# Moving the masked spread of the transposed row maxima (`maxima_T`) from the scalar engine's stream to the vector engine's, in the layer-0 attention pipeline

A Trainium2 kernel in raw Bass, reviewed for correctness before it was run.

## The reference

~~~python
import numpy as np
import jax
import jax.numpy as jnp
def _softmax(x, axis=-1):
    return jax.nn.softmax(x, axis=axis)
def _gelu(x):
    return jax.nn.gelu(x, approximate=True)
def _silu(x):
    return jax.nn.silu(x)
def _sigmoid(x):
    return jax.nn.sigmoid(x)
def _layernorm(x, axis=-1, eps=1e-05):
    m = jnp.mean(x, axis=axis, keepdims=True)
    v = jnp.var(x, axis=axis, keepdims=True)
    return (x - m) / jnp.sqrt(v + eps)
def _scatter_add(tgt, idx, src, axis=0):
    return tgt.at[idx].add(src)
def _segment_sum(src, seg, n):
    return jax.ops.segment_sum(src, seg, n)
kernel_name = 'mk_xattn_seq_d2_seqx_r4_de43a6'
def setup_inputs(seed: int=0):
    np.random.seed(seed)
    _w = jnp.asarray
    def _rec_inputs():
        import jax
        import jax.numpy as jnp
        _rk = jax.random.key(seed)
        x = -0.0002928 + 1 * jax.random.normal(jax.random.fold_in(_rk, 1), (16, 128, 256), jnp.float32)
        _lenS = 128 - jax.random.randint(jax.random.fold_in(_rk, 7), (16,), 0, max(1, 128 // 4) + 1, jnp.int32)
        _lenS2 = 128 - jax.random.randint(jax.random.fold_in(_rk, 8), (16,), 0, max(1, 128 // 4) + 1, jnp.int32)
        _ctx_768P = jax.random.normal(jax.random.fold_in(_rk, 11), (16, 16, 192), jnp.float32)
        _ctx_768c = jax.random.dirichlet(jax.random.fold_in(_rk, 511), 0.3 * jnp.ones((16,), jnp.float32), (16, 128))
        _ctx_768t = jnp.einsum('bsk,bkd->bsd', _ctx_768c, _ctx_768P)
        _ctx_768t = _ctx_768t * jax.lax.rsqrt(jnp.mean(jnp.square(_ctx_768t)) + 1e-12) * 0.953939
        ctx_768 = 2.09791e-05 + 1.00001 * (_ctx_768t + 0.3 * jax.random.normal(jax.random.fold_in(_rk, 611), (16, 128, 192), jnp.float32))
        return (x, ctx_768)
    x, ctx_768 = _rec_inputs()
    def _L0_xattn_setup():
        import jax, jax.numpy as jnp
        import numpy as np
        DIM1, DIM2, H = (256, 192, 16)
        HID = 4 * DIM1
        EPS = 1e-05
        def layernorm(x, w, b):
            mu = jnp.mean(x, axis=-1, keepdims=True)
            var = jnp.mean((x - mu) ** 2, axis=-1, keepdims=True)
            return (x - mu) * jax.lax.rsqrt(var + EPS) * w + b
        key = jax.random.key(seed)
        ks = jax.random.split(key, 12)
        s1 = 1.0 / np.sqrt(DIM1)
        s2 = 1.0 / np.sqrt(DIM2)
        sh = 1.0 / np.sqrt(HID)
        return {'x': jax.random.normal(ks[0], (4, 256, DIM1), jnp.float32), 'y': jax.random.normal(ks[1], (4, 256, DIM2), jnp.float32), 'ln1_w': jnp.ones((DIM1,), jnp.float32), 'ln1_b': jnp.zeros((DIM1,), jnp.float32), 'ln2_w': jnp.ones((DIM2,), jnp.float32), 'ln2_b': jnp.zeros((DIM2,), jnp.float32), 'ln3_w': jnp.ones((DIM1,), jnp.float32), 'ln3_b': jnp.zeros((DIM1,), jnp.float32), 'Wq': jax.random.uniform(ks[2], (DIM1, DIM1), jnp.float32, -s1, s1), 'Wkv': jax.random.uniform(ks[3], (DIM2, 2 * DIM1), jnp.float32, -s2, s2), 'Wproj': jax.random.uniform(ks[4], (DIM1, DIM1), jnp.float32, -s1, s1), 'bproj': jnp.zeros((DIM1,), jnp.float32), 'W1': jax.random.uniform(ks[5], (DIM1, HID), jnp.float32, -s1, s1), 'b1': jnp.zeros((HID,), jnp.float32), 'W2': jax.random.uniform(ks[6], (HID, DIM1), jnp.float32, -sh, sh), 'b2': jnp.zeros((DIM1,), jnp.float32)}
    _L0_xattn_all = _L0_xattn_setup()
    _L0_xattn_in = {k: v for k, v in _L0_xattn_all.items() if k in ('ln1_w', 'ln1_b', 'ln2_w', 'ln2_b', 'ln3_w', 'ln3_b', 'Wq', 'Wkv', 'Wproj', 'bproj', 'W1', 'b1', 'W2', 'b2')}
    del _L0_xattn_all
    def _L1_xattn_setup():
        import jax, jax.numpy as jnp
        import numpy as np
        EPS_RMS = 1e-05
        EPS_L2 = 1e-12
        MAX_SEQ_LEN = 1024
        D_Q, D_KV, N_HEADS = (256, 192, 16)
        HEAD_DIM = D_Q // N_HEADS
        def _rope_tables(head_dim, max_len):
            inv_freq = 1.0 / 10000.0 ** (np.arange(0, head_dim, 2, dtype=np.float32) / head_dim)
            t = np.arange(max_len, dtype=np.float32)
            freqs = np.einsum('i,j->ij', t, inv_freq)
            emb = np.concatenate([freqs, freqs], axis=-1)
            return (jnp.asarray(np.cos(emb)), jnp.asarray(np.sin(emb)))
        def _rotate(x, cos, sin):
            T = x.shape[1]
            c = cos[:T][None, :, None, :]
            s = sin[:T][None, :, None, :]
            x1, x2 = jnp.split(x, 2, axis=-1)
            return x * c + jnp.concatenate([-x2, x1], axis=-1) * s
        key = jax.random.key(seed)
        ks = jax.random.split(key, 6)
        B, T_dec, T_enc = (4, 128, 512)
        x = jax.random.normal(ks[0], (B, T_dec, D_Q), dtype=jnp.float32)
        encoder_out = jax.random.normal(ks[1], (B, T_enc, D_KV), dtype=jnp.float32)
        sq = 1.0 / np.sqrt(D_Q)
        skv = 1.0 / np.sqrt(D_KV)
        norm_w = jnp.ones((D_Q,), dtype=jnp.float32)
        wq = jax.random.normal(ks[2], (D_Q, D_Q), dtype=jnp.float32) * sq
        wkv = jax.random.normal(ks[3], (D_KV, 2 * D_Q), dtype=jnp.float32) * skv
        wout = jax.random.normal(ks[4], (D_Q, D_Q), dtype=jnp.float32) * sq
        return {'x': x, 'encoder_out': encoder_out, 'norm_w': norm_w, 'wq': wq, 'wkv': wkv, 'wout': wout}
    _L1_xattn_all = _L1_xattn_setup()
    _L1_xattn_in = {k: v for k, v in _L1_xattn_all.items() if k in ('norm_w', 'wq', 'wkv', 'wout')}
    del _L1_xattn_all
    return {'x': x, 'ctx_768': ctx_768, 'L0_xattn_ln1_w': _L0_xattn_in['ln1_w'], 'L0_xattn_ln1_b': _L0_xattn_in['ln1_b'], 'L0_xattn_ln2_w': _L0_xattn_in['ln2_w'], 'L0_xattn_ln2_b': _L0_xattn_in['ln2_b'], 'L0_xattn_ln3_w': _L0_xattn_in['ln3_w'], 'L0_xattn_ln3_b': _L0_xattn_in['ln3_b'], 'L0_xattn_Wq': _L0_xattn_in['Wq'], 'L0_xattn_Wkv': _L0_xattn_in['Wkv'], 'L0_xattn_Wproj': _L0_xattn_in['Wproj'], 'L0_xattn_bproj': _L0_xattn_in['bproj'], 'L0_xattn_W1': _L0_xattn_in['W1'], 'L0_xattn_b1': _L0_xattn_in['b1'], 'L0_xattn_W2': _L0_xattn_in['W2'], 'L0_xattn_b2': _L0_xattn_in['b2'], 'L1_xattn_norm_w': _L1_xattn_in['norm_w'], 'L1_xattn_wq': _L1_xattn_in['wq'], 'L1_xattn_wkv': _L1_xattn_in['wkv'], 'L1_xattn_wout': _L1_xattn_in['wout']}
def reference(x, ctx_768, L0_xattn_ln1_w, L0_xattn_ln1_b, L0_xattn_ln2_w, L0_xattn_ln2_b, L0_xattn_ln3_w, L0_xattn_ln3_b, L0_xattn_Wq, L0_xattn_Wkv, L0_xattn_Wproj, L0_xattn_bproj, L0_xattn_W1, L0_xattn_b1, L0_xattn_W2, L0_xattn_b2, L1_xattn_norm_w, L1_xattn_wq, L1_xattn_wkv, L1_xattn_wout):
    import jax
    import jax.numpy as jnp
    def _L0_xattn_ref(x, y, ln1_w, ln1_b, ln2_w, ln2_b, ln3_w, ln3_b, Wq, Wkv, Wproj, bproj, W1, b1, W2, b2):
        import jax, jax.numpy as jnp
        import numpy as np
        DIM1, DIM2, H = (256, 192, 16)
        HID = 4 * DIM1
        EPS = 1e-05
        def layernorm(x, w, b):
            mu = jnp.mean(x, axis=-1, keepdims=True)
            var = jnp.mean((x - mu) ** 2, axis=-1, keepdims=True)
            return (x - mu) * jax.lax.rsqrt(var + EPS) * w + b
        B, N1, C1 = x.shape
        hd = C1 // H
        scale = hd ** (-0.5)
        xn = layernorm(x, ln1_w, ln1_b)
        yn = layernorm(y, ln2_w, ln2_b)
        q = (xn @ Wq).reshape(B, N1, H, hd).transpose(0, 2, 1, 3)
        kv = (yn @ Wkv).reshape(B, y.shape[1], 2, H, hd)
        k = kv[:, :, 0].transpose(0, 2, 1, 3)
        v = kv[:, :, 1].transpose(0, 2, 1, 3)
        attn = jax.nn.softmax(jnp.einsum('bhqd,bhkd->bhqk', q, k) * scale, axis=-1)
        o = jnp.einsum('bhqk,bhkd->bhqd', attn, v).transpose(0, 2, 1, 3).reshape(B, N1, C1)
        x = x + (o @ Wproj + bproj)
        h = jax.nn.gelu(layernorm(x, ln3_w, ln3_b) @ W1 + b1, approximate=False)
        x = x + (h @ W2 + b2)
        return x
    def _L1_xattn_ref(x, encoder_out, norm_w, wq, wkv, wout):
        import jax, jax.numpy as jnp
        import numpy as np
        EPS_RMS = 1e-05
        EPS_L2 = 1e-12
        MAX_SEQ_LEN = 1024
        D_Q, D_KV, N_HEADS = (256, 192, 16)
        HEAD_DIM = D_Q // N_HEADS
        def _rope_tables(head_dim, max_len):
            inv_freq = 1.0 / 10000.0 ** (np.arange(0, head_dim, 2, dtype=np.float32) / head_dim)
            t = np.arange(max_len, dtype=np.float32)
            freqs = np.einsum('i,j->ij', t, inv_freq)
            emb = np.concatenate([freqs, freqs], axis=-1)
            return (jnp.asarray(np.cos(emb)), jnp.asarray(np.sin(emb)))
        def _rotate(x, cos, sin):
            T = x.shape[1]
            c = cos[:T][None, :, None, :]
            s = sin[:T][None, :, None, :]
            x1, x2 = jnp.split(x, 2, axis=-1)
            return x * c + jnp.concatenate([-x2, x1], axis=-1) * s
        B, T_dec, _ = x.shape
        T_enc = encoder_out.shape[1]
        cos, sin = _rope_tables(HEAD_DIM, MAX_SEQ_LEN)
        residual = x
        xn = x * jax.lax.rsqrt(jnp.mean(x * x, axis=-1, keepdims=True) + EPS_RMS) * norm_w
        q = (xn @ wq).reshape(B, T_dec, N_HEADS, HEAD_DIM)
        kv = (encoder_out @ wkv).reshape(B, T_enc, 2, N_HEADS, HEAD_DIM)
        k, v = (kv[:, :, 0], kv[:, :, 1])
        q = _rotate(q, cos, sin)
        k = _rotate(k, cos, sin)
        q = q / jnp.maximum(jnp.linalg.norm(q, axis=-1, keepdims=True), EPS_L2)
        k = k / jnp.maximum(jnp.linalg.norm(k, axis=-1, keepdims=True), EPS_L2)
        scale = jnp.sqrt(jnp.float32(HEAD_DIM))
        logits = jnp.einsum('bqhd,bkhd->bhqk', q, k) * scale
        attn = jax.nn.softmax(logits, axis=-1)
        out = jnp.einsum('bhqk,bkhd->bqhd', attn, v).reshape(B, T_dec, D_Q)
        return residual + out @ wout
    x = _L0_xattn_ref(x, ctx_768, L0_xattn_ln1_w, L0_xattn_ln1_b, L0_xattn_ln2_w, L0_xattn_ln2_b, L0_xattn_ln3_w, L0_xattn_ln3_b, L0_xattn_Wq, L0_xattn_Wkv, L0_xattn_Wproj, L0_xattn_bproj, L0_xattn_W1, L0_xattn_b1, L0_xattn_W2, L0_xattn_b2)
    x = _L1_xattn_ref(x, ctx_768, L1_xattn_norm_w, L1_xattn_wq, L1_xattn_wkv, L1_xattn_wout)
    return x
_drawn_inputs = setup_inputs
def setup_inputs(seed=0):
    import zlib
    import numpy as np
    out = dict(_drawn_inputs(seed))
    spreads = {'L0_xattn_ln1_w': (1.0, 0.6),
     'L0_xattn_ln1_b': (0.0, 0.8),
     'L0_xattn_ln2_w': (1.0, 0.6),
     'L0_xattn_ln2_b': (0.0, 0.1),
     'L0_xattn_ln3_w': (1.0, 0.2),
     'L0_xattn_ln3_b': (0.0, 0.432),
     'L0_xattn_bproj': (0.0, 0.1),
     'L0_xattn_b1': (0.0, 0.294),
     'L0_xattn_b2': (0.0, 0.1),
     'L1_xattn_norm_w': (1.0, 0.6)}
    factors = {'L0_xattn_Wq': 3.159}
    for name, (base, spread) in spreads.items():
        noise = np.random.default_rng([zlib.crc32(name.encode()), seed]).standard_normal(out[name].shape)
        drawn = base * np.exp(spread * noise) if base else spread * noise
        out[name] = jnp.asarray(drawn.astype(out[name].dtype))
    for name, factor in factors.items():
        out[name] = (out[name] * factor).astype(out[name].dtype)
    return out
~~~

## The kernel before

This version passed the check below.

Parts that the change does not touch are left out, as marked.

~~~python
import concourse.bass as bass
from concourse import mybir
from contextlib import ExitStack
fp32 = mybir.dt.float32
fp32r = mybir.dt.float32r
ALU = mybir.AluOpType
ACT = mybir.ActivationFunctionType
AX = mybir.AxisListType
NB, TOK, C1, C2, H = 16, 128, 256, 192, 16
HD = C1 // H
HID = 4 * C1
KT = C1 // 128
C2B = C2 - 128
NG = 4
GH = H // NG
MH = 128 // HD
VW = HD + 1
HM = HID // 128
NP = NB // 2
EPS = 1e-5
EPS_L2 = 1e-12
STEPS_A = NB + 6
RING = 3
AHEAD = 4
WARM_EARLY, WARM_LATE = 14, 26
LOADED = 16
HI_LO = ((0, 0), (0, 1), (1, 0))
QUARTERS = 4
def ok(tile):
    return 0 <= tile < NB
def wait(eng, sem, count):
# ... lines 32 to 35 left out
def build(nc, x, ctx, ln1_w, ln1_b, ln2_w, ln2_b, ln3_w, ln3_b, Wq, Wkv, Wproj, bproj, W1, b1, W2, b2,
          norm_w, wq, wkv, wout, ctx_T, rope, halves, picks, out):
    es = ExitStack()
    with es:
        def sb(name, *shape, dtype=fp32):
            return es.enter_context(nc.sbuf_tensor(name, list(shape), dtype))
        def ps(name):
            return es.enter_context(nc.psum_tensor(name, [128, 512], fp32))
        def sem(name):
            return es.enter_context(nc.semaphore(name))
# ... lines 46 to 50 left out
        PT = sb("PT", 128, NG, 512)
# ... lines 52 to 55 left out
        row_max = sb("row_max", 128, H)
        picks_t = sb("picks_t", 128, GH)
        stats = sb("stats", 128, 2, 12)
        wait_carrier = sb("wait_carrier", 128, 1)
# ... lines 60 to 70 left out
        wout_r = sb("wout_r", 128, 2, KT, C1, dtype=fp32r)
        ctxT_r = sb("ctxT_r", 128, 2, 2, 2 * TOK, dtype=fp32r)
        onT_r = sb("onT_r", 128, 2, KT, TOK, dtype=fp32r)
        norm_cols = sb("norm_cols", 128, KT)
        ln3_rows = sb("ln3_rows", 128, 2, C1)
# ... lines 76 to 81 left out
        W2_hi, W2_lo = (sb(n, 128, HM, C1, dtype=fp32r) for n in ("W2_hi", "W2_lo"))
        lnT_hi, lnT_lo = (sb(n, 128, KT, 2 * TOK, dtype=fp32r) for n in ("lnT_hi", "lnT_lo"))
        hT_hi, hT_lo = (sb(n, 128, HM, 2 * TOK, dtype=fp32r) for n in ("hT_hi", "hT_lo"))
        hT = W1_s[:, :, :].rearrange("p k (m n) -> p (k m) n", n=2 * TOK)
        b_xn = sb("b_xn", 128, 2, C1)
        b_stats_t, b_mean_var = sb("b_stats_t", 128, 2, 6), sb("b_mean_var", 128, 2, 2)
# ... lines 88 to 94 left out
        with first:
            def sb_a(name, *shape, dtype=fp32):
                return first.enter_context(nc.sbuf_tensor(name, list(shape), dtype))
            masked = sb_a("masked", 128, RING, 2, 4, 2, TOK, dtype=fp32r)
            qkT_r = sb_a("qkT_r", 128, RING, 2, 4, TOK, dtype=fp32r)
            xn = sb_a("xn", 128, 2, C1)
            yn = sb_a("yn", 128, 2, 2 * 128)
            inT = sb_a("inT", 128, 2, 4, TOK)
            vals = sb_a("vals", 128, 2, H, VW)
            max_cols = sb_a("max_cols", 128, 2, QUARTERS, 32)
            max_rows = sb_a("max_rows", 128, GH, TOK, dtype=fp32r)
            ones_r = sb_a("ones_r", 128, TOK, dtype=fp32r)
            ln1_rows = sb_a("ln1_rows", 128, 2, C1)
            ln2_rows = sb_a("ln2_rows", 128, 2, C2)
# ... lines 109 to 111 left out
        one_row = vals[0:1, :, :, :].rearrange("p j h w -> p (j h w)")[:, 0:128]
        keysT = sb("keysT", 128, KT, NB * TOK)
        vals_c = sb("vals_c", 128, NB, H, VW)
        masked_q = sb("masked_q", 128, 2, KT, 2, 2 * TOK)
        x_r = sb("x_r", 128, 2, KT, 2 * TOK, dtype=fp32r)
        rot_q = sb("rot_q", 128, 2, 512)
        rot_q_sin, sq_q = sb("rot_q_sin", 128, 512), sb("sq_q", 128, 512)
        banks_s = es.enter_context(nc.psum_tensor("banks_s", [128, 4, 512], fp32))
# ... lines 120 to 138 left out
        A = att_sems("a")
        C = {k: sem(f"c_{k}") for k in ("v_ready", "scores", "exped", "av", "oT_ready", "o_back", "recip", "on_ready",
                                        "on_transposed", "onT_ready", "proj_mm", "res_ready")}
        a_centred, a_qk_hi, a_qk_lo, a_masked_hi, a_masked_lo = (
            sem(f"a_{k}") for k in ("centred", "qk_hi", "qk_lo", "masked_hi", "masked_lo"))
        a_maxed, a_max_hi, a_max_lo, a_max_turned, a_maxT, a_shifted = (
            sem(f"a_{k}") for k in ("maxed", "max_hi", "max_lo", "max_turned", "maxT", "shifted"))
        c_onT_lo, c_stored, ctx_padded, ones_c_ready = (sem(k) for k in ("c_onT_lo", "c_stored", "ctx_padded", "ones_c_ready"))
# ... lines 147 to 160 left out
        def heads(ap, n=H):
            return ap.rearrange("p (h d) -> p h d", h=n)
        def each(col, n, width):
            return col.unsqueeze(2).broadcast_to([128, n, width])
        def quad(q):
            return slice(32 * q, 32 * q + 32)
# ... lines 167 to 172 left out
        def of_pair(p):
            return slice(2 * TOK * p, 2 * TOK * p + 2 * TOK)
        def in_pair(j, n):
            return slice(n * j, n * j + n)
# ... lines 177 to 181 left out
        def _(sp):
# ... lines 183 to 190 left out
            sp.dma_start(halves_t[:, :], halves).then_inc(halves_loaded, LOADED)
            sp.dma_start(picks_t[:, :], picks).then_inc(halves_loaded, LOADED)
            load_in(2, 2, in_loaded)
            sp.dma_start(bproj_row[:, :], bproj.unsqueeze(0).broadcast_to([128, C1])).then_inc(bproj_loaded, LOADED)
            load_in(3, 3, in_loaded)
            sp.dma_start(W1_s[:, :, :], W1.rearrange("(t p) n -> p t n", p=128)).then_inc(w1_loaded, LOADED)
            for n, w in enumerate((ln3_w, ln3_b)):
                sp.dma_start(ln3_rows[:, n, :], w.unsqueeze(0).broadcast_to([128, C1])).then_inc(w_b1_loaded, LOADED)
            sp.dma_start(norm_cols[:, :], norm_w.rearrange("(t p) -> p t", p=128), allow_slow_non_contiguous=True).then_inc(w_b1_loaded, LOADED)
            sp.dma_start(b1_cols[:, :], b1.rearrange("(t p) -> p t", p=128), allow_slow_non_contiguous=True).then_inc(w_b1_loaded, LOADED)
            for t in range(AHEAD, NB):
                sp.wait_ge(A["norm_done"], 2 * (t - AHEAD) + 2)
                load_in(t, t % AHEAD, in_loaded)
                if t == AHEAD:
                    sp.dma_start(Wproj_s[:, :, :], Wproj.rearrange("(t p) n -> p t n", p=128)).then_inc(w_out_loaded, LOADED)
                    sp.dma_start(b2_row[:, :], b2.unsqueeze(0).broadcast_to([128, C1])).then_inc(w_out_loaded, LOADED)
                elif t == AHEAD + 2:
                    sp.dma_start(W2_s[:, :, :], W2.rearrange("(t p) n -> p t n", p=128)).then_inc(w_mlp_loaded, LOADED)
# ... lines 209 to 229 left out
        def _(pool):
# ... lines 231 to 238 left out
            def inverse_std(t):
                if ok(t):
                    j = t % 2
                    pool.wait_ge(A["stats_ready"], 2 * t + 2)
# ... lines 243 to 247 left out
            def residual_bias(t):
                if ok(t):
                    pool.wait_ge(a_centred, 2 * t + 1)
                    if t == 0:
# ... lines 252 to 254 left out
            def masked_lo(t):
                if ok(t):
                    r = t % RING
                    pool.wait_ge(a_qk_lo, t + 1)
                    wait(pool, a_shifted, t - 2)
                    for half in range(2):
                        ones = halves_t[:, half:half + 1].unsqueeze(2).broadcast_to([128, 4, TOK])
                        nc.gpsimd.tensor_tensor(masked[:, r, 1, :, half, :], qkT_r[:, r, 1, :, :].bitcast(fp32), ones, ALU.mult)\
                            .then_inc(a_masked_lo, 1)
            def step_a(s):
# ... lines 265 to 396 left out
            keys_norms(7)
            queries_norms(4)
            queries_norms(5)
            queries_norms(6)
            queries_norms(7)
        @block.scalar
        def _(act):
            for n, v in enumerate((ln1_w, ln1_b)):
                act.dma_start(row_1[:, C1 * n:C1 * n + C1], v.unsqueeze(0)).then_inc(ln_rows_loaded, LOADED)
            for n, v in enumerate((ln2_w, ln2_b)):
                act.dma_start(row_2[:, C2 * n:C2 * n + C2], v.unsqueeze(0)).then_inc(ln_rows_loaded, LOADED)
            act.wait_ge(const_ready, 3)
            nc.scalar.activation(wait_carrier[:, :], minus_half[:, 0:1], ACT.Exp).then_inc(act_warm, 1)
            def inputs_T(t):
                if ok(t):
                    act.wait_ge(A["in_transposed"], t + 1)
                    wait(act, A["v_mm"], t - 1)
                    nc.scalar.activation(inT[:, t % 2, :, :], bank_t[:, :].rearrange("p (a b) -> p a b", a=4), ACT.Copy)\
                        .then_inc(A["inT_ready"], 1)
            def queries_keys_hi(t):
                if ok(t):
                    act.wait_ge(A["qk_mm"], t + 1)
                    wait(act, a_shifted, t - 2)
                    nc.scalar.activation(qkT_r[:, t % RING, 0, :, :], bank_qk[:, :].rearrange("p (a b) -> p a b", a=4), ACT.Copy)\
                        .then_inc(a_qk_hi, 1)
            def masked_hi(t):
                if ok(t):
                    act.wait_ge(a_qk_hi, t + 1)
                    for half in range(2):
                        nc.scalar.activation(masked[:, t % RING, 0, :, half, :], qkT_r[:, t % RING, 0, :, :].bitcast(fp32),
                                             ACT.Copy, scale=halves_t[:, half:half + 1]).then_inc(a_masked_hi, 1)
            def values_a(t):
                if ok(t):
                    act.wait_ge(A["v_mm"], t + 1)
                    wait(act, A["av"], t - 1)
                    nc.scalar.activation(vals[:, t % 2, :, 0:HD], heads(bank_o[:, 0:C1]), ACT.Copy).then_inc(A["v_ready"], 1)
            def maxima_T(t, bank=bank_qk):
                if ok(t):
                    act.wait_ge(a_max_turned, t + 1)
                    wait(act, a_shifted, t)
                    for r in range(GH):
                        last = nc.scalar.activation(max_rows[:, r, :], bank[:, 0:TOK], ACT.Copy, scale=picks_t[:, r:r + 1])
                    last.then_inc(a_maxT, 1)
            def exps_a(t):
                if ok(t):
                    act.wait_ge(a_shifted, t + 1)
                    wait(act, A["av"], t)
                    for h in range(2):
                        nc.scalar.activation(PT[:, 2 * h:2 * h + 2, :], banks_s[:, 2 * h:2 * h + 2, :], ACT.Exp, scale=HD ** -0.5)\
                            .then_inc(A["exped"], 1)
            def out_T(t):
                if ok(t):
                    act.wait_ge(A["av"], t + 1)
                    wait(act, A["o_back"], t)
                    nc.scalar.activation(oT[:, :], bank_t[:, :], ACT.Copy).then_inc(A["oT_ready"], 1)
            def on_T(t):
                if ok(t):
                    act.wait_ge(A["on_transposed"], t + 1)
                    wait(act, A["proj_mm"], t)
                    nc.scalar.activation(onT[:, :, :], bank_y[:, 0:C1].rearrange("p (a b) -> p a b", a=KT), ACT.Copy)\
                        .then_inc(A["onT_ready"], 1)
            def lnT_b(p, bank):
                act.wait_ge(b_T, p + 1)
                wait(act, b_w1, 4 * p)
                nc.scalar.activation(lnT_hi[:, :, :], joined(bank[:, :]), ACT.Copy).then_inc(b_lnT_hi, 1)
            def raw_b(u):
                act.wait_ge(b_w1, u + 1)
                nc.scalar.activation(hT[:, part(u), :], bank_qk[:, :].rearrange("p (a b) -> p a b", a=2), ACT.Copy).then_inc(b_raw, 1)
            def step_a(s):
                exps_a(s - 4)
                queries_keys_hi(s - 1)
                on_T(s - 5)
                masked_hi(s - 1)
                out_T(s - 4)
                values_a(s - 2)
                maxima_T(s - 3)
                inputs_T(s)
            act.wait_ge(rows_spread, 1)
            nc.scalar.activation(ln1_rows[:, :, :], bank_qk[:, :].rearrange("p (n c) -> p n c", n=2), ACT.Copy).then_inc(rows_ready, 1)
            nc.scalar.activation(ln2_rows[:, :, :], bank_o[:, 0:2 * C2].rearrange("p (n c) -> p n c", n=2), ACT.Copy).then_inc(rows_ready, 1)
            act.wait_ge(ones_ready, 1)
            inputs_T(0)
            act.wait_ge(halves_loaded, 2 * LOADED)
            nc.scalar.activation(ones_r[:, :], minus_half[:, 0:1].broadcast_to([128, TOK]), ACT.Copy, scale=-2.0).then_inc(picks_ready, 1)
            queries_keys_hi(0)
            inputs_T(1)
            masked_hi(0)
            values_a(0)
            queries_keys_hi(1)
            inputs_T(2)
            masked_hi(1)
            values_a(1)
            queries_keys_hi(2)
            maxima_T(0, bank_y)
            inputs_T(3)
            masked_hi(2)
            exps_a(0)
            queries_keys_hi(3)
            masked_hi(3)
            out_T(0)
            values_a(2)
            maxima_T(1)
            inputs_T(4)
            for s in range(5, NB):
                step_a(s)
            step_a(NB)
            lnT_b(0, bank_t)
            exps_a(NB - 3)
            maxima_T(NB - 2, bank_t)
            on_T(NB - 4)
            values_a(NB - 1)
            out_T(NB - 3)
            exps_a(NB - 2)
            maxima_T(NB - 1, bank_t)
            raw_b(0)
            on_T(NB - 3)
            exps_a(NB - 1)
            out_T(NB - 2)
            def gelu_first(u):
                act.wait_ge(b_raw, u + 1)
                for m in (2 * u, 2 * u + 1):
                    last = nc.scalar.activation(hT[:, m, :], hT[:, m, :], ACT.Gelu, bias=b1_cols[:, m:m + 1])
                last.then_inc(b_gelu, 1)
                act.wait_ge(b_gelu, u + 1)
                nc.scalar.activation(hT_hi[:, part(u), :], hT[:, part(u), :], ACT.Copy).then_inc(b_hT_hi, 1)
            def gelu_b(p, u, bank):
                act.wait_ge(b_w1, 4 * p + u + 1)
                wait(act, b_hT_lo, 4 * p + u - 3)
                for k in range(2):
                    m = 2 * u + k
                    last = nc.scalar.activation(hT[:, m, :], bank[:, in_pair(k, 256)], ACT.Gelu, bias=b1_cols[:, m:m + 1])
                last.then_inc(b_gelu, 1)
            def hidden_hi(p, u):
                act.wait_ge(b_gelu, 4 * p + u + 1)
                if p:
                    for j in range(2):
                        act.wait_ge(b_down[j], 4 * p + u - 3)
                nc.scalar.activation(hT_hi[:, part(u), :], hT[:, part(u), :], ACT.Copy).then_inc(b_hT_hi, 1)
            act.wait_ge(w_b1_loaded, 4 * LOADED)
            gelu_first(0)
            on_T(NB - 2)
            gelu_b(0, 1, bank_qk)
            hidden_hi(0, 1)
            out_T(NB - 1)
            gelu_b(0, 2, bank_s[2])
            hidden_hi(0, 2)
            on_T(NB - 1)
            gelu_b(0, 3, bank_s[3])
            hidden_hi(0, 3)
            def values_c(p, bank):
                act.wait_ge(c_v_mm, p + 1)
                nc.scalar.activation(vals_c[:, in_pair(p, 2), :, 0:HD], bank[:, :].rearrange("p (j h d) -> p j h d", j=2, h=H), ACT.Copy)\
                    .then_inc(C["v_ready"], 1)
            def keys_squares(p):
# ... lines 551 to 553 left out
            def keys_out(p, bank):
                act.wait_ge(c_kT, p + 1)
                nc.scalar.activation(keysT[:, :, of_pair(p)], joined(bank[:, :]), ACT.Copy).then_inc(c_keys, 1)
            def mean_square(t):
                act.wait_ge(b_x, t + 1)
                wait(act, c_mean_sq, t)
                nc.scalar.activation(x_sq, tile_of(t), ACT.Square, scale=EPS_L2 * C1 ** -0.5, accum_out=mean_sq[:, t:t + 1])\
                    .then_inc(c_mean_sq, 1)
            def inputs_hi(p, bank):
                act.wait_ge(c_xT, p + 1)
                wait(act, c_q, p)
                nc.scalar.activation(x_r[:, 0], joined(bank[:, :]), ACT.Copy).then_inc(c_x_hi, 1)
            def queries_squares(p):
                act.wait_ge(c_qadd, p + 1)
                wait(act, c_qsum, p)
                nc.scalar.activation(sq_q[:, :], rot_q[:, p % 2, :], ACT.Square).then_inc(c_qsq, 1)
            def queries_out(p, bank):
                act.wait_ge(c_qT, p + 1)
                wait(act, C["scores"], NG * (2 * p - 2))
                for half in range(2):
                    nc.scalar.activation(masked_q[:, p % 2, :, half, :], joined(bank[:, :]), ACT.Copy, scale=halves_t[:, half:half + 1])\
                        .then_inc(c_masked, 1)
            def exps_c(t):
                act.wait_ge(C["scores"], NG * t + NG)
                wait(act, C["av"], t)
                for h in range(2):
                    nc.scalar.activation(PT[:, 2 * h:2 * h + 2, :], banks_s[:, 2 * h:2 * h + 2, :], ACT.Exp, scale=HD ** 0.5)\
                        .then_inc(C["exped"], 1)
            def out_T_c(t, bank):
                act.wait_ge(C["av"], t + 1)
                wait(act, C["o_back"], t)
                nc.scalar.activation(oT[:, :], bank[:, :], ACT.Copy).then_inc(C["oT_ready"], 1)
            def out_hi(t, bank):
                act.wait_ge(C["on_transposed"], t + 1)
                wait(act, C["proj_mm"], t)
                nc.scalar.activation(onT_r[:, 0], joined(bank[:, 0:C1]), ACT.Copy).then_inc(C["onT_ready"], 1)
            act.wait_ge(ones_c_ready, 1)
            lnT_b(1, bank_o)
# ... lines 592 to 766 left out
        def _(pe):
# ... lines 768 to 773 left out
            def inputs_a(t):
                if ok(t):
                    j = t % 2
                    pe.wait_ge(A["norm_done"], 2 * t + 2)
# ... lines 778 to 783 left out
            def queries_keys_a(t):
                if ok(t):
                    j = t % 2
                    pe.wait_ge(A["inT_ready"], t + 1)
                    wait(pe, a_qk_lo, t)
                    wait(pe, a_maxT, t - 2)
                    for m in range(KT):
                        for k in range(KT):
# ... lines 792 to 798 left out
            def values_a(t):
                if ok(t):
                    wait(pe, A["v_ready"], t)
                    wait(pe, A["on_ready"], t - 2)
# ... lines 803 to 805 left out
            def score_terms(t, rows, columns, stop):
                r = t % RING
                for tile in range(KT):
                    for n, (a, b) in enumerate(HI_LO):
                        for g in range(QUARTERS):
                            last = mm(bank_s[g][:, 2 * TOK * tile:2 * TOK * (tile + 1)], qkT_r[quad(g), r, a, rows + tile, :],
                                      masked[quad(g), r, b, columns + tile, :, :], start=n == 0 and (stop or tile == 0), stop=stop and n == 2)
                            if stop and tile == KT - 1 and n == 2:
                                last.then_inc(A["scores"], 1)
            def scores_a(t):
                if ok(t):
                    pe.wait_ge(a_masked_hi, 2 * t + 2)
                    pe.wait_ge(a_masked_lo, 2 * t + 2)
# ... lines 819 to 821 left out
            def maxima_a(t, bank=bank_qk):
                if ok(t):
                    pe.wait_ge(a_max_lo, t + 1)
                    if bank is bank_qk:
# ... lines 826 to 828 left out
                    else:
                        pe.wait_ge(b_lnT_lo, 1)
                        pe.wait_ge(A["oT_ready"], t - 1)
                    nc.tensor.transpose(bank[:, 0:TOK], max_cols[:, t % 2, :, :].rearrange("p g c -> p (g c)"), ident[:, :])\
                        .then_inc(a_max_turned, 1)
            def shifted_a(t):
                if ok(t):
                    pe.wait_ge(a_maxed, 2 * upto(t + 2))
                    wait(pe, A["exped"], 2 * t)
                    score_terms(t, KT, 0, False)
                    pe.wait_ge(a_maxT, t + 1)
                    for g in range(QUARTERS):
                        last = mm(bank_s[g][:, :], ones_r[quad(g), :], max_rows[quad(g), :, :], start=False, stop=True)
                    last.then_inc(a_shifted, 1)
            def weighted_a(t):
                if ok(t):
                    pe.wait_ge(A["v_ready"], t + 1)
                    pe.wait_ge(A["exped"], 2 * t + 2)
                    if ok(t + 1):
                        pe.wait_ge(A["inT_ready"], upto(t + 4))
                    if t > NB - 4:
                        pe.wait_ge(b_lnT_lo, 1)
                        pe.wait_ge(a_maxT, t + 2 if t < NB - 1 else NB)
                    wait(pe, A["oT_ready"], t)
                    for h in range(H):
                        g, block = h % MH // 2, 2 * (h // MH) + h % 2
                        row, col = 32 * (h % GH), 128 * (h // GH)
                        last = mm(bank_t[row:row + VW, col:col + 128], vals[:, t % 2, h, :], PT[:, g, 128 * block:128 * block + 128],
                                  start=True, stop=True)
                    last.then_inc(A["av"], 1)
            def back_a(t):
                if ok(t):
                    pe.wait_ge(A["oT_ready"], t + 1)
                    pe.wait_ge(A["v_ready"], upto(t + 3))
# ... lines 863 to 866 left out
            def normed_a(t):
                if ok(t):
                    pe.wait_ge(A["on_ready"], t + 1)
                    wait(pe, A["res_ready"], t)
# ... lines 871 to 873 left out
            def project_a(t):
                if ok(t):
                    pe.wait_ge(A["onT_ready"], t + 1)
                    for k in range(KT):
# ... lines 878 to 1463 left out
        def _(dve):
# ... lines 1465 to 1484 left out
            def centre_b(p):
                dve.wait_ge(b_stats, 2 * p + 2)
                wait(dve, b_T, p)
                for j in range(2):
                    v.scalar_tensor_tensor(b_xn[:, j, :], tile_of(2 * p + j), b_mean_var[:, j, 0:1], ln3_rows[:, 0, :],
                                           ALU.subtract, ALU.mult).then_inc(b_centred, 1)
            def normalise_b(p):
                dve.wait_ge(b_rstd, p + 1)
                for j in range(2):
                    dve.wait_ge(b_centred, 2 * p + j + 1)
                    v.scalar_tensor_tensor(b_xn[:, j, :], b_xn[:, j, :], b_rstd_t[:, j:j + 1], ln3_rows[:, 1, :],
                                           ALU.mult, ALU.add).then_inc(b_norm, 1)
            def split_lnT(p, bank):
                dve.wait_ge(b_lnT_hi, p + 1)
# ... lines 1499 to 1503 left out
            def statistics(t):
                if ok(t):
                    j = t % 2
                    dve.wait_ge(in_loaded[t % AHEAD], 2 * LOADED * (t // AHEAD + 1))
# ... lines 1508 to 1513 left out
            def normalise(t):
                if ok(t):
                    j = t % 2
                    dve.wait_ge(A["stats_ready"], 2 * t + 2)
                    wait(dve, A["in_transposed"], t - 1)
                    v.scalar_tensor_tensor(xn[:, j, :], tile_of(t), mean_var[:, j, 0:1], ln1_rows[:, 0, :],
                                           ALU.subtract, ALU.mult).then_inc(a_centred, 1)
                    v.scalar_tensor_tensor(yn[:, j, 0:C2], ctx_in[:, t % AHEAD, 0:C2], mean_var[:, j, 2:3], ln2_rows[:, 0, :],
                                           ALU.subtract, ALU.mult).then_inc(a_centred, 1)
                    dve.wait_ge(A["rstd_ready"], t + 1)
                    dve.wait_ge(a_centred, 2 * t + 1)
                    v.scalar_tensor_tensor(xn[:, j, :], xn[:, j, :], rstd[:, j, 0:1], ln1_rows[:, 1, :],
                                           ALU.mult, ALU.add).then_inc(A["norm_done"], 1)
                    dve.wait_ge(a_centred, 2 * t + 2)
                    v.scalar_tensor_tensor(yn[:, j, 0:C2], yn[:, j, 0:C2], rstd[:, j, 1:2], ln2_rows[:, 1, :],
                                           ALU.mult, ALU.add).then_inc(A["norm_done"], 1)
            def queries_keys_lo(t):
                if ok(t):
                    r = t % RING
                    dve.wait_ge(a_qk_hi, t + 1)
                    v.tensor_tensor(qkT_r[:, r, 1, :, :], bank_qk[:, :].rearrange("p (a b) -> p a b", a=4),
                                    qkT_r[:, r, 0, :, :].bitcast(fp32), ALU.subtract).then_inc(a_qk_lo, 1)
            def maxima(t):
                if ok(t):
                    j = t % 2
                    dve.wait_ge(A["scores"], QUARTERS * (t + 1))
                    wait(dve, a_max_lo, t)
                    for h in range(2):
                        v.tensor_reduce(row_max[:, 8 * h:8 * h + 8],
                                        banks_s[:, 2 * h:2 * h + 2, :].rearrange("p n (r k) -> p (n r) k", k=TOK),
                                        AX.X, ALU.max).then_inc(a_maxed, 1)
                    by_quarter = row_max[:, :].rearrange("p (g r) -> p g r", g=QUARTERS)
                    dve.wait_ge(a_maxed, 2 * t + 2)
                    wait(dve, a_max_turned, t - 1)
                    v.tensor_copy(max_cols[:, j, :, 0:GH].bitcast(fp32r), by_quarter).then_inc(a_max_hi, 1)
                    dve.wait_ge(a_max_hi, t + 1)
                    v.tensor_tensor(max_cols[:, j, :, GH:2 * GH], by_quarter, max_cols[:, j, :, 0:GH], ALU.subtract)\
                        .then_inc(a_max_lo, 1)
            def heads_a(t):
                if ok(t):
                    o = bank_o[:, :].rearrange("p (h d) -> p h d", h=H)
                    dve.wait_ge(A["o_back"], t + 1)
                    v.reciprocal(row_sums_inv[:, :], o[:, :, HD]).then_inc(A["recip"], 1)
                    dve.wait_ge(A["recip"], t + 1)
                    wait(dve, A["on_transposed"], t)
                    v.tensor_tensor(heads(on[:, :]), o[:, :, 0:HD], each(row_sums_inv[:, :], H, HD), ALU.mult)\
                        .then_inc(A["on_ready"], 1)
            def residual_a(t):
                if ok(t):
                    dve.wait_ge(A["proj_mm"], t + 1)
                    dve.wait_ge(A["bias_added"], t + 1)
                    v.tensor_tensor(tile_of(t), tile_of(t), bank_y[:, 0:C1], ALU.add).then_inc(A["res_ready"], 1)
            def step_a(s, stats=statistics, norm=normalise):
                stats(s)
                heads_a(s - 5)
                residual_a(s - 6)
                norm(s)
                queries_keys_lo(s - 1)
                maxima(s - 2)
            statistics(0)
            dve.wait_ge(rows_ready, 2)
            normalise(0)
            statistics(1)
            normalise(1)
            dve.wait_ge(a_padded, 2)
            statistics(2)
            queries_keys_lo(0)
            normalise(2)
            statistics(3)
            queries_keys_lo(1)
            maxima(0)
            normalise(3)
            queries_keys_lo(2)
            maxima(1)
            statistics(4)
            normalise(4)
            queries_keys_lo(3)
            maxima(2)
            w1_split(0)
            w1_split(1)
            for s in range(5, NB):
                step_a(s)
                if s == 8:
                    w1_split(2)
                elif s == 10:
                    w1_split(3)
                elif s == 12:
                    dve.wait_ge(A["res_ready"], 2)
                    stats_b(0)
                elif s == 14:
                    dve.wait_ge(w_b1_loaded, 4 * LOADED)
                    centre_b(0)
                    normalise_b(0)
            for n in (1, 3):
                v.memset(ctx_in[C2B:, n, :], 0.0).then_inc(ctx_padded, 1)
            step_a(NB)
            split_lnT(0, bank_t)
            heads_a(NB - 4)
            residual_a(NB - 5)
            dve.wait_ge(A["res_ready"], 4)
            stats_b(1)
            maxima(NB - 1)
            residual_a(NB - 4)
            heads_a(NB - 3)
            centre_b(1)
            normalise_b(1)
            residual_a(NB - 3)
            heads_a(NB - 2)
            residual_a(NB - 2)
            heads_a(NB - 1)
            for u in range(3):
                hidden_lo(0, u)
            residual_a(NB - 1)
            def res_b(p, j, bank):
                dve.wait_ge(b_down[j], 4 * p + 4)
                dve.wait_ge(b_bias, 2 * p + j + 1)
                v.tensor_tensor(tile_of(2 * p + j), tile_of(2 * p + j), bank[:, 0:C1], ALU.add).then_inc(b_x, 1)
            def weights_c(n):
                if n < KT:
                    scale = norm_cols[:, n:n + 1]
                    hi, lo, w = by_tile(wq_r[:, 0, n, :]), by_tile(wq_r[:, 1, n, :]), by_quad(wq_s[:, n, :])
                    v.tensor_scalar(hi, w, scale, None, ALU.mult).then_inc(wq_hi, 1)
                    dve.wait_ge(wq_hi, n + 1)
                    for t in range(KT):
                        v.scalar_tensor_tensor(lo[:, :, t, :], w[:, :, t, :], scale, hi[:, :, t, :].bitcast(fp32),
                                               ALU.mult, ALU.subtract).then_inc(wq_lo, 1)
                else:
                    v.tensor_copy(wout_r[:, 0], wout_s[:, :, :]).then_inc(wout_hi, 1)
                    dve.wait_ge(wout_hi, 1)
                    v.tensor_tensor(wout_r[:, 1], wout_s[:, :, :], wout_r[:, 0].bitcast(fp32), ALU.subtract).then_inc(wout_lo, 1)
            def rotated(out, out_sin, bank, n):
                cos = rope_t[:, 0, :].unsqueeze(1).broadcast_to([128, n, HD])
                sin = rope_t[:, 1, :].rearrange("p (s d) -> p s d", s=2).unsqueeze(1).broadcast_to([128, n, 2, HD // 2])
                swapped = bank.rearrange("p (h s d) -> p h s d", s=2, d=HD // 2)[:, :, ::-1, :]
                first = v.tensor_tensor(heads(out, n), heads(bank, n), cos, ALU.mult)
                return first, v.tensor_tensor(out_sin.rearrange("p (h s d) -> p h s d", s=2, d=HD // 2), swapped, sin, ALU.mult)
            def keys_turns(p, bank):
                dve.wait_ge(c_kv, p + 1)
                wait(dve, c_kT, p)
# ... lines 1653 to 1663 left out
            def keys_units(p):
                dve.wait_ge(c_kinv, p + 1)
                v.tensor_tensor(heads(rot_k, 2 * H), heads(rot_k, 2 * H), each(norm_k_inv[:, :], 2 * H, HD), ALU.mult).then_inc(c_kunit, 1)
            def inputs_lo(p, bank):
                dve.wait_ge(c_x_hi, p + 1)
# ... lines 1669 to 1686 left out
            def queries_units(p):
                dve.wait_ge(c_qinv, p + 1)
                rot = heads(rot_q[:, p % 2, :], 2 * H)
                v.tensor_tensor(rot, rot, each(norm_q_inv[:, :], 2 * H, HD), ALU.mult).then_inc(c_qunit, 1)
            def heads_out(t, bank):
                o = bank[:, :].rearrange("p (h d) -> p h d", h=H)
# ... lines 1693 to 1695 left out
                wait(dve, C["on_transposed"], t)
                v.tensor_tensor(heads(on[:, :]), o[:, :, 0:HD], each(row_sums_inv[:, :], H, HD), ALU.mult).then_inc(C["on_ready"], 1)
            def out_lo(t, bank):
                dve.wait_ge(C["onT_ready"], t + 1)
# ... lines 1700 to 1900 left out
_INS = ['x', 'ctx_768', 'L0_xattn_ln1_w', 'L0_xattn_ln1_b', 'L0_xattn_ln2_w', 'L0_xattn_ln2_b', 'L0_xattn_ln3_w',
        'L0_xattn_ln3_b', 'L0_xattn_Wq', 'L0_xattn_Wkv', 'L0_xattn_Wproj', 'L0_xattn_bproj', 'L0_xattn_W1',
        'L0_xattn_b1', 'L0_xattn_W2', 'L0_xattn_b2', 'L1_xattn_norm_w', 'L1_xattn_wq', 'L1_xattn_wkv', 'L1_xattn_wout']
def kernel(**inputs):
# ... lines 1905 to 1909 left out
    for name in _INS:
        a = np.ascontiguousarray(inputs[name])
        arrays[f"in_{name}"] = a
        args.append(nc.dram_tensor(f"in_{name}", a.shape, mybir.dt.from_np(a.dtype), kind="ExternalInput").ap())
    inv_freq = 1.0 / 10000.0 ** (np.arange(0, HD, 2, dtype=np.float32) / HD)
    angles = np.einsum('i,j->ij', np.arange(TOK, dtype=np.float32), inv_freq)
    rope = np.stack([np.cos(np.concatenate([angles, angles], -1)),
                     np.concatenate([-np.sin(angles), np.sin(angles)], -1)], 1).astype(np.float32)
    ctx_T = np.ascontiguousarray(inputs["ctx_768"].reshape(NB * TOK, C2).T)
    arrays["in_ctx_T"] = ctx_T
    args.append(nc.dram_tensor("in_ctx_T", ctx_T.shape, fp32, kind="ExternalInput").ap())
    arrays["in_rope"] = rope
    args.append(nc.dram_tensor("in_rope", rope.shape, fp32, kind="ExternalInput").ap())
    halves = np.repeat(np.tile(np.eye(2, dtype=np.float32), (4, 1)), HD, 0)
    arrays["in_halves"] = halves
    args.append(nc.dram_tensor("in_halves", halves.shape, fp32, kind="ExternalInput").ap())
    rows, heads = np.arange(128) % 32, np.arange(GH)
    picks = -((rows[:, None] == heads) | (rows[:, None] == GH + heads)).astype(np.float32)
    arrays["in_picks"] = picks
    args.append(nc.dram_tensor("in_picks", picks.shape, fp32, kind="ExternalInput").ap())
    out = nc.dram_tensor("out_0", (NB, TOK, C1), fp32, kind="ExternalOutput").ap()
# ... lines 1931 to 1934 left out
~~~

## The change

Each tile's row maxima are transposed by the tensor engine. They are then multiplied by the four columns of `picks_t` to fill `max_rows`, which a matmul against `ones_r` subtracts from the scores. The scalar engine did this with four `Copy` activations per tile; the change does it with one broadcast `tensor_tensor` on the vector engine. This takes four instructions per tile off the scalar engine, and the semaphores `a_max_turned`, `a_shifted` and `a_maxT` keep their meaning. The calls go into the vector engine's prologue, its `step_a` and its tail.

~~~diff
--- before.py
+++ after.py
@@ -429,15 +429,8 @@
                 if ok(t):
                     act.wait_ge(A["v_mm"], t + 1)
                     wait(act, A["av"], t - 1)
                     nc.scalar.activation(vals[:, t % 2, :, 0:HD], heads(bank_o[:, 0:C1]), ACT.Copy).then_inc(A["v_ready"], 1)
-            def maxima_T(t, bank=bank_qk):
-                if ok(t):
-                    act.wait_ge(a_max_turned, t + 1)
-                    wait(act, a_shifted, t)
-                    for r in range(GH):
-                        last = nc.scalar.activation(max_rows[:, r, :], bank[:, 0:TOK], ACT.Copy, scale=picks_t[:, r:r + 1])
-                    last.then_inc(a_maxT, 1)
             def exps_a(t):
                 if ok(t):
                     act.wait_ge(a_shifted, t + 1)
                     wait(act, A["av"], t)
@@ -468,9 +461,8 @@
                 on_T(s - 5)
                 masked_hi(s - 1)
                 out_T(s - 4)
                 values_a(s - 2)
-                maxima_T(s - 3)
                 inputs_T(s)
             act.wait_ge(rows_spread, 1)
             nc.scalar.activation(ln1_rows[:, :, :], bank_qk[:, :].rearrange("p (n c) -> p n c", n=2), ACT.Copy).then_inc(rows_ready, 1)
             nc.scalar.activation(ln2_rows[:, :, :], bank_o[:, 0:2 * C2].rearrange("p (n c) -> p n c", n=2), ACT.Copy).then_inc(rows_ready, 1)
@@ -486,29 +478,25 @@
             inputs_T(2)
             masked_hi(1)
             values_a(1)
             queries_keys_hi(2)
-            maxima_T(0, bank_y)
             inputs_T(3)
             masked_hi(2)
             exps_a(0)
             queries_keys_hi(3)
             masked_hi(3)
             out_T(0)
             values_a(2)
-            maxima_T(1)
             inputs_T(4)
             for s in range(5, NB):
                 step_a(s)
             step_a(NB)
             lnT_b(0, bank_t)
             exps_a(NB - 3)
-            maxima_T(NB - 2, bank_t)
             on_T(NB - 4)
             values_a(NB - 1)
             out_T(NB - 3)
             exps_a(NB - 2)
-            maxima_T(NB - 1, bank_t)
             raw_b(0)
             on_T(NB - 3)
             exps_a(NB - 1)
             out_T(NB - 2)
@@ -1548,8 +1536,14 @@
                     v.tensor_copy(max_cols[:, j, :, 0:GH].bitcast(fp32r), by_quarter).then_inc(a_max_hi, 1)
                     dve.wait_ge(a_max_hi, t + 1)
                     v.tensor_tensor(max_cols[:, j, :, GH:2 * GH], by_quarter, max_cols[:, j, :, 0:GH], ALU.subtract)\
                         .then_inc(a_max_lo, 1)
+            def maxima_T(t, bank=bank_qk):
+                if ok(t):
+                    dve.wait_ge(a_max_turned, t + 1)
+                    wait(dve, a_shifted, t)
+                    v.tensor_tensor(max_rows[:, :, :], bank[:, 0:TOK].unsqueeze(1).broadcast_to([128, GH, TOK]),
+                                    each(picks_t[:, :], GH, TOK), ALU.mult).then_inc(a_maxT, 1)
             def heads_a(t):
                 if ok(t):
                     o = bank_o[:, :].rearrange("p (h d) -> p h d", h=H)
                     dve.wait_ge(A["o_back"], t + 1)
@@ -1566,8 +1560,9 @@
             def step_a(s, stats=statistics, norm=normalise):
                 stats(s)
                 heads_a(s - 5)
                 residual_a(s - 6)
+                maxima_T(s - 3)
                 norm(s)
                 queries_keys_lo(s - 1)
                 maxima(s - 2)
             statistics(0)
@@ -1583,12 +1578,14 @@
             queries_keys_lo(1)
             maxima(0)
             normalise(3)
             queries_keys_lo(2)
+            maxima_T(0, bank_y)
             maxima(1)
             statistics(4)
             normalise(4)
             queries_keys_lo(3)
+            maxima_T(1)
             maxima(2)
             w1_split(0)
             w1_split(1)
             for s in range(5, NB):
@@ -1611,9 +1608,11 @@
             heads_a(NB - 4)
             residual_a(NB - 5)
             dve.wait_ge(A["res_ready"], 4)
             stats_b(1)
+            maxima_T(NB - 2, bank_t)
             maxima(NB - 1)
+            maxima_T(NB - 1, bank_t)
             residual_a(NB - 4)
             heads_a(NB - 3)
             centre_b(1)
             normalise_b(1)
~~~

## The check

The check is the build for the chip, then a run in the instruction-level simulator with its race detector on. The run must end, and the outputs must be finite and agree with the reference within bounds. The ways it can end:

A. it passes
B. a data race: two accesses to the same memory (SBUF, PSUM or DRAM) that nothing orders, a PSUM bank conflict among them
C. a semaphore race: a wait that different increments can meet, or an increment or clear that is not ordered with a wait and can change what the wait sees
D. deadlock or hang: instructions wait on each other for ever, whether the build finds the cycle, the simulator stops, or the run times out
E. NaN or inf turns up in an output or on the way
F. wrong values: finite, but they differ from the reference by more than the check allows
G. a read of memory that was never written or still holds another tile's data, or an access out of bounds
H. the build refuses the kernel: no space, an operand or instruction that the hardware rules do not allow, or a check of the builder such as low-precision accumulation
I. the chip stops the program with an error

## The review, before the run

**Riskiest: where the call sits in the vector engine's order.** The new `step_a(s)` runs `maxima_T(s - 3)`, `norm(s)`, `queries_keys_lo(s - 1)`, `maxima(s - 2)`. `maxima_T(t)` blocks on `dve.wait_ge(a_max_turned, t + 1)`, and the stream is in order. The tensor engine must therefore be able to do the transpose `maxima_a(s - 3)` before `queries_keys_lo(s - 1)` has run.

The transpose goes to `bank_qk`, the bank that `queries_keys_lo` reads. The tensor engine's step order is not shown, but the version that passed fixes it:
- `queries_keys_a(t)` waits `wait(pe, a_maxT, t - 2)`, so it only knows that `maxima_T(t - 3)` is done.
- The old scalar stream ran `queries_keys_hi(s - 1)` before `maxima_T(s - 3)`.
- Suppose the transpose of s-3 preceded `queries_keys_a(s - 1)`. The projection would then overwrite columns 0:128 before the scalar engine read them. If some other wait protected them, the old scalar stream would have blocked on itself.

So the bank's order is projection s-1, its hi and lo reads, transpose s-3, `maxima_T(s - 3)`, projection s. The transpose overwrites columns that `queries_keys_lo(s - 1)` subtracts from. The old version was race-free, so the transpose must wait, directly or through other engines, for `a_qk_lo >= s`. The hidden lines under `if bank is bank_qk:` are the likely place.

With numbers, at s = 5:
- The prologue has run `queries_keys_lo(0..3)`, so `a_qk_lo` = 4. `maxima_T(0)` and `maxima_T(1)` have run, so `a_maxT` = 2.
- `queries_keys_a(4)` may proceed and fills `bank_qk`.
- The vector engine reaches `maxima_T(2)` and waits for `a_max_turned >= 3`.
- The transpose of tile 2 needs `a_qk_lo >= 5`, which `queries_keys_lo(4)` supplies. That call sits behind `maxima_T(2)` in the same stream.

Neither engine can move. `queries_keys_lo(4)` has no other call site. The prologue has the opposite order, `queries_keys_lo(3)` and then `maxima_T(1)`, which agrees with the bank order above.

**Prologue.** `maxima_T(0, bank_y)` needs only `maxima(0)` and the transpose into `bank_y`. `maxima_T(1)` needs `a_shifted >= 1`. `shifted_a(0)` needs `a_maxed >= 4`, which the earlier `maxima(1)` supplies, and `a_maxT >= 1`. Nothing visible blocks before s = 5.

**`picks_t` load.** No `halves_loaded` wait is visible on the vector engine. The scalar engine waits `halves_loaded, 2 * LOADED` before `masked_hi(0)`. `scores_a(0)` waits on `a_masked_hi`, and `maxima(0)` waits on `scores`, so the load is ordered transitively.

**`ones_r`.** It used to precede `a_maxT` on the same engine. It still precedes `masked_hi(0)`, which the tensor engine awaits before any scores.

**`max_rows` reuse.** `wait(dve, a_shifted, t)` holds the write until the previous tile's matmuls have read it. `a_maxT` rises by one per tile, as before.

**`bank_y` reuse.** `shifted_a(0)` waits `a_maxT >= 1`, and `normed_a(0)` depends on it through exps and heads.

**Operands.** Both inputs are [128, 4, 128] views and the output is [128, 4, 128]. Only one input is in PSUM, within the Trainium skill's PSUM page limit of one such tensor input for a vector instruction. The fp32r output matches the one in `queries_keys_lo`. Stride-0 broadcasts of both forms are already used with `each` and `rope_t`.

**Numerics.** The factors are -1 and 0 on the same hi and lo values, rounded to fp32r on write as before.

**Tail.** `maxima_T(NB - 2, bank_t)` follows `split_lnT(0, bank_t)`, and `maxima_T(NB - 1, bank_t)` follows `maxima(NB - 1)`. Both are plausible, but they come after the block.

**Least trusted:** `maxima_T(s - 3)` placed ahead of `queries_keys_lo(s - 1)` in `step_a`.

Chances: A 5%, B 2%, C 1%, D 89%, E 0.5%, F 1%, G 0.5%, H 1%, I 0%.

Forecast: D.

## The result

The version deadlocked.

~~~text
DeadlockException: Deadlock detected!
simulate(): machine quiescent with 8 timeline(s) still parked — deadlock:
  core 0 I-1898: parked on DeviceAcquire { device: Engine { engine: PE, component: WAIT_STAGE }, role: OTHER, parts: DeviceParts { mask: 65535, mode: 0 } }
  core 0 I-1898: parked on SemWait { wait: SyncWait { sync_type: semaphore, id: 165, ant_name: Some("a_qk_lo"), wait_mode: sem_ge_imm, wait_value: Some(5), wait_reg: None }, receive_overhead_ns: 29 }
  core 0 I-1900: parked on DeviceAcquire { device: Engine { engine: PE, component: WAIT_STAGE }, role: OTHER, parts: DeviceParts { mask: 65535, mode: 0 } }
  core 0 I-233: parked on SemWait { wait: SyncWait { sync_type: semaphore, id: 163, ant_name: Some("a_centred"), wait_mode: sem_ge_imm, wait_value: Some(11), wait_reg: None }, receive_overhead_ns: 35 }
  core 0 I-235: parked on DeviceAcquire { device: Engine { engine: Pool, component: WAIT_STAGE }, role: OTHER, parts: DeviceParts { mask: 65535, mode: 0 } }
  core 0 I-5772: parked on SemWait { wait: SyncWait { sync_type: semaphore, id: 171, ant_name: Some("a_max_turned"), wait_mode: sem_ge_imm, wait_value: Some(3), wait_reg: None }, receive_overhead_ns: 11 }
  core 0 I-613: parked on SemWait { wait: SyncWait { sync_type: semaphore, id: 134, ant_name: Some("a_in_transposed"), wait_mode: sem_ge_imm, wait_value: Some(6), wait_reg: None }, receive_overhead_ns: 4 }
  core 0 I-95: parked on SemWait { wait: SyncWait { sync_type: semaphore, id: 133, ant_name: Some("a_norm_done"), wait_mode: sem_ge_imm, wait_value: Some(12), wait_reg: None }, receive_overhead_ns: 0 }
  Core 0: PE waits for DVE, DVE waits for PE.
  Core 0: PE is stuck at I-1898 (Matmult, kernel.py:820): a_qk_lo (Sem165) is 4 and must be >= 5. DVE I-5784 (TensorTensor, kernel.py:1522) would add 1, but comes 8 instructions after I-5772, where DVE is stuck; 11 more instructions would add to it.
  Core 0: DVE is stuck at I-5772 (EventSemaphore, just before kernel.py:1544): a_max_turned (Sem171) is 2 and must be >= 3. PE I-1898 (Matmult, kernel.py:820) would add 1, but PE is stuck at it; 13 more instructions would add to it.
  Core 0: ACT is stuck at I-613 (EventSemaphore, just before kernel.py:414): a_in_transposed (Sem134) is 5 and must be >= 6. PE I-1904 (Matmult, kernel.py:770) would add 1, but comes 5 instructions after I-1898, where PE is stuck; 10 more instructions would add to it.
[cut]
~~~

## The repair

A later version passed the same check. Against the failing version:

~~~diff
--- before.py
+++ after.py
@@ -1555,43 +1555,43 @@
             def residual_a(t):
                 if ok(t):
                     dve.wait_ge(A["proj_mm"], t + 1)
                     dve.wait_ge(A["bias_added"], t + 1)
                     v.tensor_tensor(tile_of(t), tile_of(t), bank_y[:, 0:C1], ALU.add).then_inc(A["res_ready"], 1)
             def step_a(s, stats=statistics, norm=normalise):
                 stats(s)
                 heads_a(s - 5)
                 residual_a(s - 6)
-                maxima_T(s - 3)
                 norm(s)
                 queries_keys_lo(s - 1)
                 maxima(s - 2)
+                maxima_T(s - 3)
             statistics(0)
             dve.wait_ge(rows_ready, 2)
             normalise(0)
             statistics(1)
             normalise(1)
             dve.wait_ge(a_padded, 2)
             statistics(2)
             queries_keys_lo(0)
             normalise(2)
             statistics(3)
             queries_keys_lo(1)
             maxima(0)
             normalise(3)
             queries_keys_lo(2)
+            maxima(1)
             maxima_T(0, bank_y)
-            maxima(1)
             statistics(4)
             normalise(4)
             queries_keys_lo(3)
+            maxima(2)
             maxima_T(1)
-            maxima(2)
             w1_split(0)
             w1_split(1)
             for s in range(5, NB):
                 step_a(s)
                 if s == 8:
                     w1_split(2)
                 elif s == 10:
                     w1_split(3)
                 elif s == 12:
~~~

## Which parts matter

Each of these was run through the same check:

- the repair without its part at lines 1582 to 1583 (from `maxima_T(0, bank_y)`) of the failing version: passed the check
- the repair without its part at lines 1587 to 1588 (from `maxima_T(1)`) of the failing version: passed the check
- only the part of the repair at lines 1564 to 1564 (from `maxima_T(s - 3)`) of the failing version: deadlocked, as before
- only the part of the repair at lines 1568 to 1568 (from `statistics(0)`) of the failing version: deadlocked, as before
- only the part of the repair at lines 1582 to 1583 (from `maxima_T(0, bank_y)`) of the failing version: deadlocked, as before
- only the part of the repair at lines 1587 to 1588 (from `maxima_T(1)`) of the failing version: deadlocked, as before

## Why

**The fault.** The new `step_a` calls `maxima_T(s - 3)` before `norm(s)` and `queries_keys_lo(s - 1)`. `maxima_T` begins with `dve.wait_ge(a_max_turned, t + 1)`, and the vector engine's stream is in order. Everything written after that wait, `queries_keys_lo(s - 1)` included, is held until the tensor engine has transposed tile s-3. That transpose itself waits for the held call.

**Code order on each engine.**
- Vector engine, step s: the wait in `maxima_T(s - 3)` comes first, then `norm(s)`, then `queries_keys_lo(s - 1)`, which increments `a_qk_lo`.
- Tensor engine: the transpose in `maxima_a` waits on `a_qk_lo` and itself carries `.then_inc(a_max_turned, 1)`.

**The numbers.** The vector engine is stuck with `a_max_turned` at 2 where 3 is needed. That is t + 1 with t = 2, so s = 5, the first trip of `for s in range(5, NB)`. The prologue ran `queries_keys_lo(0)` to `queries_keys_lo(3)`, which gives `a_qk_lo` its 4.

The tensor engine is stuck at I-1898 with `a_qk_lo (Sem165) is 4 and must be >= 5`. The tool says that I-1898 itself would add the missing `a_max_turned`, so it is the transpose of tile 2. The fifth `a_qk_lo` is due from I-5784, `queries_keys_lo(4)`, which `comes 8 instructions after I-5772, where DVE is stuck`. Each side holds what the other needs.

The other parked engines follow from this.
- The scalar engine waits in `inputs_T(5)` for the sixth `a_in_transposed`, which the tensor engine adds only after I-1898.
- Pool waits for `a_centred` 11, which `normalise(5)` would supply. That call sits behind the same stuck wait.
- `a_norm_done` 12, also parked on, comes from `normalise(5)` too.

**What repairs it.** Two edits in `step_a` act together: `maxima_T(s - 3)` is deleted from its place before `norm(s)` and added after `maxima(s - 2)`. `queries_keys_lo(s - 1)` then runs first, the transpose's wait is met, and `a_max_turned` arrives. This cures the cycle: no wait was removed or lowered.

Either edit alone deadlocks. With only the addition, the early call is still there and blocks at s = 5 as before. With only the deletion, no `maxima_T(2)` exists in the loop, so `pe.wait_ge(a_maxT, t + 1)` in `shifted_a(2)` loses its supplier. That second deadlock is read from the code, since its log is not shown.

**What has nothing to do with it.** The two prologue swaps each proved unnecessary: the repair without either one passed, and each alone deadlocked. The repair with both left out was not run. The tail calls were not changed and passed.

**Not settled.** Whether `maxima_T(s - 3)` must also follow `maxima(s - 2)` was not tested in the loop. Placing it directly after `queries_keys_lo(s - 1)` would break this cycle, and the prologue passed with `maxima_T(1)` in that relative position. In `step_a` it is not run.

## On a chip

By the code it would hang on a chip too: the two in-order streams hold each other's semaphore increments, and nothing else supplies the missing ones. The Trainium skill's page "Debugging Trainium Hangs" lists an unsatisfiable set of semaphore waits among the causes of kernel-level hangs. No chip run is shown.

## The review in hindsight

The review was right in letter, place and numbers. The deciding step was to recover the bank's order from the version that passed: the old scalar stream ran `queries_keys_hi(s - 1)` before `maxima_T(s - 3)`, so the transpose of tile s-3 had to follow both reads of projection s-1 in `bank_qk`. From that it predicted that "The transpose of tile 2 needs `a_qk_lo >= 5`, which `queries_keys_lo(4)` supplies". The tool printed exactly that wait, on the transpose itself.

Its check that the prologue has the opposite order, `queries_keys_lo(3)` before `maxima_T(1)`, also held: the vector engine is parked on the wait for `a_max_turned` 3, which `maxima_T(2)` in the loop issues, so its prologue had completed.

It wrote only that the transpose must wait "directly or through other engines", since the wait line is left out. The tool shows that the wait is direct.

One thing went unmentioned. `norm(s)` is held behind the same call, which is why Pool's wait on `a_centred` and the wait on `a_norm_done` were parked as well. This does not change the cycle.

## What to carry to other kernels

When work moves from one engine's in-order stream to another's, list what the new stream does after the moved wait, and check whether the producer of that wait needs any of it. A buffer that two stages share in turn fixes an order, and the new stream must issue its calls in that order; here, reading `bank_qk` for one tile had to come before waiting for the transpose written over it. Check the steady loop apart from the prologue: here the prologue had the safe order and the loop did not.
